# Graph convolution layer followed by a feed-forward with routed low-rank experts

A Trainium2 kernel in raw Bass, and a series of changes to it. Each change is traced through the code, then its result is given.

The kernel first builds slot tables for 5000 edges, grouping them by 79 tiles of 128 nodes, and then runs a software pipeline over the tiles. For each tile the Pool gathers rows of `x` by indirect DMA, the Vector engine normalises them, the Scalar engine makes the high float32r parts, and the Tensor engine sums messages and multiplies by the weights. Edges that do not fit the 128 slots of a tile go through a conditional spill branch that accumulates into `spill_dram`. Each engine runs its own stream, and semaphores whose targets grow with the tile index order the shared buffers `u`, `xg`, `pin`, `pw` and the PSUM banks. Small tick instructions on `tick_pool` stand on the Pool between a wait and the DMA that follows it.

## The inputs

The reference program's inputs, by name, type and shape:

~~~text
x: float32 [10000, 1024]
src: int32 [5000]
dst: int32 [5000]
L0_gnn_W: float32 [1024, 1024]
L0_gnn_b: float32 [1024]
L0_ffn_base_W: float32 [1024, 1024]
L0_ffn_base_b: float32 [1024]
L0_ffn_shared_A: float32 [16, 1024]
L0_ffn_shared_B: float32 [1024, 16]
L0_ffn_routed_A: float32 [6, 16, 1024]
L0_ffn_routed_B: float32 [6, 1024, 16]
L0_ffn_router_W: float32 [6, 1024]
L0_ffn_router_b: float32 [6]
~~~

## The kernel

This version passes the check below. Parts that the changes do not touch are left out, as marked.

~~~python
from contextlib import ExitStack
import concourse.bass as bass
from concourse import mybir
F32 = mybir.dt.float32
F32R = mybir.dt.float32r
BF16 = mybir.dt.bfloat16
I32 = mybir.dt.int32
U32 = mybir.dt.uint32
ALU = mybir.AluOpType
ACT = mybir.ActivationFunctionType
AX = mybir.AxisListType
P = 128
N = 10000
D = 1024
E = 5000
TILES = -(-N // P)
NPAD = TILES * P
CHUNKS = -(-E // P)
EPAD = CHUNKS * P
KB = D // P
HALF = 512
EXPERTS, RANK, TOPK = 6, 16, 2
ROUTED = RANK
LOGITS = RANK * (EXPERTS + 1)
HCOLS = LOGITS + EXPERTS
KLOW = LOGITS + 1
LN_EPS = 1e-5
GATE_EPS = 1e-6
GROUP = HALF // TILES
GROUPS = -(-CHUNKS // GROUP)
SPILLW = D + 1
FAR = 20000
class Chain:
    def __init__(self, sem, per):
        self.sem, self.per, self.tile, self.at = sem, per, 0, 0
    def start(self, tile):
        self.tile, self.at = tile, 0
    def link(self, eng, ins):
        self.at += 1
        ins.then_inc(self.sem, 1)
        eng.wait_ge(self.sem, self.tile * self.per + self.at)
    def end(self):
        assert self.at == self.per, (self.at, self.per)
class Step:
    def __init__(self, k, q):
        self.k, self.q, self.i = k, q, 2 * k + q
    def has(self, a):
        return not isinstance(self.i, int) or 0 <= self.i + a < TILES
    def tile(self, a):
        return self.i + a
    def par(self, a):
        return (self.q + a) % 2
    def half(self, a):
        return self.k + (self.q + a) // 2
def pipeline(eng, body, first, last):
    a, b = 2, TILES - 2
    b -= (b - a) % 2
    for i in range(first, a):
        body(Step(i // 2, i % 2))
    with eng.Fori(a // 2, b // 2) as k:
        body(Step(k, 0))
        body(Step(k, 1))
    for i in range(b, last + 1):
        body(Step(i // 2, i % 2))
def gnn_ffn(nc, x, src, dst, w_t, b, base_t, a_t, b_low, router_b, out, deg_dram, spill_dram):
    with ExitStack() as ctx:
        def sem(name):
            return ctx.enter_context(nc.semaphore(name))
        def bank(name):
            return ctx.enter_context(nc.psum_tensor(name, [P, HALF], F32))
# ... lines 71 to 73 left out
        def place(name, shape, dt, offset=None):
            n = size[dt]
            for s in shape[1:]:
                n *= s
            here = at[0] if offset is None else offset
            if offset is None:
                at[0] += -(-n // 32) * 32
            return nc.alloc_sbuf_tensor_at(name, shape, dt, offset=here), here
        def sb(name, shape, dt, offset=None):
            return place(name, shape, dt, offset)[0]
# ... lines 84 to 101 left out
        y = [sb(f"y{q}", [P, D], F32) for q in range(2)]
        g_hi = sb("g_hi", [P, D], F32R)
        g_lo = sb("g_lo", [P, D], F32R)
        u = sb("u", [P, SPILLW], F32)
        xg = sb("xg", [P, D], F32)
        shared_end = at[0]
        xb = [sb(f"xb{q}", [P, D], F32) for q in range(2)]
# ... lines 109 to 112 left out
        rb_rows = sb("rb_rows", [P, EXPERTS], F32)
        before = sb("before", [P, EXPERTS, EXPERTS], F32)
        slot_row = sb("slot_row", [P, TILES], U32)
        slot_node = sb("slot_node", [P, TILES], F32)
        deg_col = sb("deg_col", [P, TILES], F32)
        tick = sb("tick", [P, 1], F32)
        tick_pool = sb("tick_pool", [P, 1], F32)
        row_now = sb("row_now", [P, 1], U32)
        neg_half = sb("neg_half", [P, 4], F32)
        pin = sb("pin", [P, 4], F32)
        pw = sb("pw", [P, 4], F32)
        st = sb("st", [P, 4, 6], F32)
        mv = sb("mv", [P, 2, 2], F32)
# ... lines 126 to 145 left out
        hs_lo = sb("hs_lo", [KLOW, P], F32R)
        spill_flag = sb("spill_flag", [1, 1], I32)
        spill_row = sb("spill_row", [P, CHUNKS], U32)
        spill_key = sb("spill_key", [P, CHUNKS], F32)
# ... lines 150 to 181 left out
        ctx.enter_context(nc.sbuf_tensor("slab", [P, slab // 4 + 16], F32))
# ... lines 183 to 230 left out
        spill_added, spill_chain, spill_back, spill_pick = (
            sem("spill_added"), sem("spill_chain"), sem("spill_back"), sem("spill_pick"))
        def rows(t):
            return bass.ds(t * P, P)
        block = ctx.enter_context(nc.Block())
        @block.sync
        def _(sp):
            sp.dma_start(src_i[:], src.rearrange("(p c) -> p c", c=CHUNKS)).then_inc(edges_in, 16)
            sp.dma_start(dst_i[:], dst.rearrange("(p c) -> p c", c=CHUNKS)).then_inc(edges_in, 16)
            for k in range(KB):
                sp.dma_start(w_raw[:, k, :], w_t[k * P:(k + 1) * P, :]).then_inc(w_in[k], 16)
            for q in range(2):
                sp.dma_start(xb[q][:], x[q * P:(q + 1) * P, :]).then_inc(x_in[q], 16)
            sp.dma_start(b_rows[:], b.partition_broadcast(P)).then_inc(rows_in, 16)
            sp.dma_start(rb_rows[:], router_b.partition_broadcast(P)).then_inc(rows_in, 16)
            for k in range(KB):
                sp.dma_start(base_raw[:, k, :], base_t[k * P:(k + 1) * P, :]) \
                    .then_inc(base_in[k], 16)
            sp.dma_start(a_raw[:], a_t.rearrange("(k p) n -> p k n", p=P)).then_inc(a_in, 16)
            sp.dma_start(bl_raw[:], b_low).then_inc(bl_in, 16)
            sp.wait_ge(deg_ok, 1)
            sp.dma_start(deg_dram.rearrange("(t p) a -> t (p a)", p=P), deg_t[:]) \
                .then_inc(deg_stored, 16)
            def step(s):
                if s.has(-2):
                    sp.wait_ge(out_ok, 2 * (s.tile(-2) + 1))
                    sp.dma_start(out[rows(s.tile(-2)), :], y[s.par(-2)][:]).then_inc(out_stored, 16)
                if s.has(2):
                    sp.wait_ge(y_ok, 2 * (s.tile(0) + 1))
                    sp.dma_start(xb[s.par(2)][:], x[rows(s.tile(2)), :]) \
                        .then_inc(x_in[s.par(2)], 16)
            pipeline(sp, step, 0, TILES + 1)
            sp.wait_ge(deg_stored, 16)
            sp.wait_ge(out_stored, 16 * TILES)
        @block.gpsimd
        def _(pool):
            nc.gpsimd.memset(ident[:], 0.0).then_inc(zeroed, 1)
            nc.gpsimd.memset(low_b[:], 1.0).then_inc(zeroed, 1)
            nc.gpsimd.memset(before[:], 1.0).then_inc(zeroed, 1)
            nc.gpsimd.iota(iota_i[:], pattern=[[1, P]], base=0, channel_multiplier=0) \
                .then_inc(consts, 1)
            pool.wait_ge(zeroed, 3)
            nc.gpsimd.affine_select(out=ident[:], in_=ident[:], compare_op=ALU.not_equal, fill=1.0,
# ... lines 274 to 276 left out
                                    base=0, pattern=[[1, P]], channel_multiplier=-1) \
                .then_inc(consts, 1)
            nc.gpsimd.affine_select(out=before[:], in_=before[:], compare_op=ALU.is_gt, fill=0.0,
                                    base=0, pattern=[[1, EXPERTS], [-1, EXPERTS]],
                                    channel_multiplier=0).then_inc(consts, 1)
            nc.gpsimd.memset(ones_b[:], 1.0).then_inc(consts, 1)
            nc.gpsimd.memset(tick_pool[:], 1.0)
            nc.gpsimd.memset(ones[:], 1.0).then_inc(consts, 1)
            nc.gpsimd.memset(neg_half[:], -0.5).then_inc(consts, 1)
            nc.gpsimd.memset(pin[:], 1.0).then_inc(consts, 1)
            nc.gpsimd.memset(hs[:], 1.0).then_inc(consts, 1)
            for k in range(KB):
                pool.wait_ge(w_in[k], 16)
# ... lines 290 to 304 left out
                .then_inc(rest_lo_ok, 1)
            def gather(t):
                nc.gpsimd.tensor_copy(row_now[:], slot_row[:, bass.ds(t, 1)]).then_inc(row_copied, 1)
                nc.gpsimd.tensor_copy(pin[:, 2:3], deg_col[:, bass.ds(t, 1)]) \
                    .then_inc(row_copied, 1)
                pool.wait_ge(row_copied, 2 * (t + 1))
                nc.gpsimd.tensor_tensor(tick_pool[:], tick_pool[:], tick_pool[:], ALU.mult)
                nc.gpsimd.indirect_dma_start(
                    xg[:], None, x, bass.IndirectOffsetOnAxis(ap=row_now[:, 0:1], axis=0),
                    bounds_check=N - 1, oob_is_err=False).then_inc(rows_gathered, 16)
                nc.gpsimd.indirect_dma_start(
                    pin[:, 3:4], None, deg_dram,
                    bass.IndirectOffsetOnAxis(ap=row_now[:, 0:1], axis=0),
                    bounds_check=N - 1, oob_is_err=False).then_inc(degs_gathered, 16)
            pool.wait_ge(tables_ok, 1)
            pool.wait_ge(deg_stored, 16)
            spills = pool.value_load(spill_flag[0:1, 0:1], min_val=0, max_val=1)
            with pool.If(spills > 0):
                nc.gpsimd.iota(lane_i[:], pattern=[[0, 1]], base=0, channel_multiplier=1) \
                    .then_inc(spill_low_ok, 1)
                nc.gpsimd.memset(spill_low, 1.0).then_inc(spill_low_ok, 1)
                pool.wait_ge(spill_low_ok, 2)
                nc.gpsimd.affine_select(out=spill_low, in_=spill_low, compare_op=ALU.is_gt,
                                        fill=0.0, base=0, pattern=[[-1, P]],
                                        channel_multiplier=1).then_inc(spill_low_ok, 1)
                nc.gpsimd.memset(spill_ones, 1.0).then_inc(spill_low_ok, 1)
                pool.wait_ge(spill_keys_ok, 1)
                nc.gpsimd.memset(u[:], 0.0).then_inc(spill_zeroed, 1)
                nc.gpsimd.memset(xg[:], 0.0).then_inc(spill_zeroed, 1)
                pool.wait_ge(spill_zeroed, 2)
                with pool.Fori(0, TILES + 1) as t:
                    pool.dma_start(spill_dram[rows(t), :], u[:]).then_inc(spill_zero_ok, 16)
                pool.wait_ge(spill_zero_ok, 16 * (TILES + 1))
                pool.wait_ge(deg_stored, 16)
                with pool.Fori(0, CHUNKS) as c:
                    nc.gpsimd.tensor_copy(row_now[:], spill_row[:, bass.ds(c, 1)]) \
                        .then_inc(spill_copied, 1)
                    pool.wait_ge(spill_copied, c + 1)
                    nc.gpsimd.tensor_tensor(tick_pool[:], tick_pool[:], tick_pool[:], ALU.mult)
                    nc.gpsimd.indirect_dma_start(
                        xg[:], None, x, bass.IndirectOffsetOnAxis(ap=row_now[:, 0:1], axis=0),
                        bounds_check=N - 1, oob_is_err=False).then_inc(spill_in, 16)
                    nc.gpsimd.indirect_dma_start(
                        pin[:, 3:4], None, deg_dram,
                        bass.IndirectOffsetOnAxis(ap=row_now[:, 0:1], axis=0),
                        bounds_check=N - 1, oob_is_err=False).then_inc(spill_deg_in, 16)
                    pool.wait_ge(spill_deg_in, 16 * (c + 1))
                    pool.wait_ge(spill_var_ok, c + 1)
                    nc.gpsimd.tensor_tensor(pw[:], pin[:], neg_half[:], ALU.pow) \
                        .then_inc(spill_pow_ok, 1)
                    pool.wait_ge(spill_sum_ok, 2 * (c + 1))
                    nc.gpsimd.tensor_tensor(tick_pool[:], tick_pool[:], tick_pool[:], ALU.mult)
                    nc.gpsimd.indirect_dma_start(
                        spill_dram, bass.IndirectOffsetOnAxis(ap=target[:, 0:1], axis=0), u[:],
                        None, bounds_check=NPAD + P - 1, oob_is_err=True, compute_op=ALU.add) \
                        .then_inc(spill_added, 16)
                    pool.wait_ge(spill_added, 16 * (c + 1))
            nc.gpsimd.memset(xg[:], 0.0).then_inc(consts, 1)
            pool.wait_ge(consts, 10)
            gather(0)
            def step(s):
                if s.has(1):
                    n = s.tile(1)
                    pool.wait_ge(degs_gathered, 16 * (n + 1))
                    pool.wait_ge(stats_ok, n + 1)
                    if not (isinstance(n, int) and n == 0):
                        pool.wait_ge(scales_ok, n)
                        pool.wait_ge(sum_done, n)
                    nc.gpsimd.tensor_tensor(pw[:], pin[:], neg_half[:], ALU.pow) \
                        .then_inc(rstd_ok, 1)
                    pool.wait_ge(self_ok, 2 * (n + 1))
                    nc.gpsimd.tensor_tensor(tick_pool[:], tick_pool[:], tick_pool[:], ALU.mult)
                    with pool.If(spills > 0):
                        pool.dma_start(u[:], spill_dram[rows(n), :], accum_op=ALU.add) \
                            .then_inc(spill_back, 16)
                        pool.wait_ge(spill_back, 16 * (n + 1))
                    pool.sem_inc(self_full, 1)
                if s.has(2):
                    f = s.tile(2)
                    pool.wait_ge(g_hi_ok, f)
                    pool.wait_ge(g_lo_ok, 2 * f)
                    pool.wait_ge(rstd_ok, f)
                    gather(f)
                if s.has(0):
                    c = s.tile(0)
                    pool.wait_ge(ystats_ok, c + 1)
                    nc.gpsimd.tensor_tensor(rstdy[:], piny[:], neg_half[:, 0:1], ALU.pow) \
                        .then_inc(rstdy_ok, 1)
            pipeline(pool, step, -1, TILES - 1)
        @block.scalar
        def _(act):
            for k in range(KB):
                act.wait_ge(w_in[k], 16)
                nc.scalar.activation(w_hi[:, k, :], w_raw[:, k, :], ACT.Copy).then_inc(w_hi_ok, 1)
            for k in range(KB):
                act.wait_ge(base_in[k], 16)
                nc.scalar.activation(base_hi[:, k, :], base_raw[:, k, :], ACT.Copy) \
                    .then_inc(rest_hi_ok, 1)
            act.wait_ge(a_in, 16)
            nc.scalar.activation(a_hi[:], a_raw[:], ACT.Copy).then_inc(rest_hi_ok, 1)
            act.wait_ge(bl_in, 16)
            nc.scalar.activation(bl_hi[:], bl_raw[:], ACT.Copy).then_inc(rest_hi_ok, 1)
            def prepare(s):
                n = s.tile(1)
                first = isinstance(n, int) and n == 0
                act.wait_ge(scales_ok, n + 1)
                if not first:
                    act.wait_ge(ut_done, 2 * n)
                nc.scalar.activation(u[:, 0:D], xb[s.par(1)][:], ACT.Identity,
                                     bias=shift[:, 0:1], scale=scale[:, 0:1]).then_inc(self_ok, 1)
                nc.scalar.activation(u[:, D:D + 1], dis[s.par(1)][:], ACT.Copy) \
                    .then_inc(self_ok, 1)
                act.wait_ge(g_ok, n + 1)
                if not first:
                    act.wait_ge(sum_done, n)
                nc.scalar.activation(g_hi[:], xg[:], ACT.Copy).then_inc(g_hi_ok, 1)
            def step(s):
                if s.has(1):
                    prepare(s)
                if s.has(-1):
                    p = s.tile(-1)
                    for h in range(2):
                        act.wait_ge(zt_done, 2 * p + h + 1)
                        if h == 0 and s.has(-2):
                            act.wait_ge(second_done, 2 * p)
                        nc.scalar.activation(z_hi[:, 4 * h:4 * h + 4, :],
                                             bt[h][:].rearrange("p (k n) -> p k n", n=P),
                                             ACT.Copy).then_inc(z_hi_ok, 1)
                    act.wait_ge(logits_ok, p + 1)
                    nc.scalar.activation(ex[:], lg[:], ACT.Exp, accum_out=ex_sum[:]) \
                        .then_inc(exp_ok, 1)
                if s.has(1):
                    n = s.tile(1)
                    for h in range(2):
                        act.wait_ge(ut_done, 2 * n + h + 1)
                        if h == 0 and s.has(0):
                            act.wait_ge(first_done, 2 * n)
                        nc.scalar.activation(u_hi[:, 4 * h:4 * h + 4, :],
                                             bt[h][:].rearrange("p (k n) -> p k n", n=P),
                                             ACT.Copy).then_inc(u_hi_ok, 1)
                if s.has(-1):
                    p = s.tile(-1)
                    act.wait_ge(hst_done, p + 1)
                    nc.scalar.activation(hs_hi[:], bm[0:KLOW, 0:P], ACT.Copy).then_inc(hs_hi_ok, 1)
            pipeline(act, step, -1, TILES)
        @block.tensor
        def _(pe):
            pe.wait_ge(hot_ok, 1)
            pe.wait_ge(consts, 9)
            for c in range(CHUNKS):
                last = nc.tensor.matmul(bo[0][0:TILES, c:c + 1], hot_tile[:, c, :], ones_b[:],
                                        start=True, stop=True)
            last.then_inc(counts_done, 1)
            pe.wait_ge(hot_ok, 2)
            for c in range(CHUNKS):
                nc.tensor.matmul(bh[0:TILES, 0:P], hot_tile[:, c, :], hot_local[:, c, :],
                                 start=(c == 0), stop=(c == CHUNKS - 1)).then_inc(deg_done, 1)
            for c in range(CHUNKS):
                nc.tensor.matmul(bm[:, 0:TILES], hot_local[:, c, :], hot_tile[:, c, :],
                                 start=(c == 0), stop=(c == CHUNKS - 1)).then_inc(deg_done, 1)
            pe.wait_ge(carry_ok, 1)
            banks = [bt[0], bt[1], bg[0], bg[1]]
            for g in range(GROUPS):
                c0, c1 = g * GROUP, min((g + 1) * GROUP, CHUNKS)
                if g >= len(banks):
                    pe.wait_ge(prefix_used, g - len(banks) + 1)
                ps = banks[g % len(banks)][:, 0:(c1 - c0) * TILES]
                nc.tensor.matmul(ps, low_b[:], hot_tile[:, c0:c1, :].rearrange("p c t -> p (c t)"),
                                 start=True, stop=False)
                pe.wait_ge(consts_cast, 2)
                nc.tensor.matmul(ps, ones_rows[:],
                                 carry[:, c0:c1, :].rearrange("p c t -> p (c t)"),
                                 start=False, stop=True).then_inc(prefix_done, 1)
            pe.wait_ge(slots_hot_ok, 1)
            for c in range(CHUNKS):
                last = nc.tensor.matmul(bo[1][:, 0:3 * TILES], hot_slot[:, c, :],
                                        slot_vals[:, c, :, :].rearrange("p v t -> p (v t)"),
                                        start=(c == 0), stop=(c == CHUNKS - 1))
            last.then_inc(slots_done, 1)
            pe.wait_ge(max_ok, 1)
            nc.tensor.transpose(bo[0][0:1, 0:P], pos_max[:], ident[:]).then_inc(max_done, 1)
            pe.wait_ge(tables_ok, 1)
            spills = pe.value_load(spill_flag[0:1, 0:1], min_val=0, max_val=1)
            with pe.If(spills > 0):
                pe.wait_ge(spill_low_ok, 4)
                with pe.Fori(0, CHUNKS) as c:
                    pe.wait_ge(spill_diag_ok, c + 1)
                    nc.tensor.matmul(bm[:, 0:P], spill_ones, spill_diag, start=True, stop=True) \
                        .then_inc(spill_keys_done, 1)
                    pe.wait_ge(spill_v_ok, c + 1)
                    pe.wait_ge(spill_same_ok, c + 1)
                    for h in range(2):
                        nc.tensor.matmul(bt[h][:], same, u[:, h * HALF:(h + 1) * HALF],
                                         start=True, stop=True)
                    nc.tensor.matmul(bh[:, 0:1], same, u[:, D:D + 1], start=True, stop=True) \
                        .then_inc(spill_sum_done, 1)
            def product(ps, hi, lo, m_hi, m_lo, n, ends):
                for k in range(KB):
                    nc.tensor.matmul(ps, hi[:, k, :], m_hi[:, k, n], start=(k == 0), stop=False)
                    nc.tensor.matmul(ps, hi[:, k, :], m_lo[:, k, n], start=False, stop=False)
                    last = nc.tensor.matmul(ps, lo[:, k, :], m_hi[:, k, n], start=False,
                                            stop=(ends and k == KB - 1))
                return last
            def transposes(of, done):
                for h in range(2):
                    for k in range(4):
                        last = nc.tensor.transpose(bt[h][:, k * P:(k + 1) * P],
                                                   of[:, (4 * h + k) * P:(4 * h + k + 1) * P],
                                                   ident[:])
                    last.then_inc(done, 1)
            def step(s):
                if s.has(0):
                    c = s.tile(0)
                    pe.wait_ge(u_hi_ok, 2 * (c + 1))
                    pe.wait_ge(u_lo_ok, 2 * (c + 1))
                    if not s.has(-1):
                        pe.wait_ge(w_hi_ok, KB)
                        pe.wait_ge(w_lo_ok, KB)
                    else:
                        pe.wait_ge(y_ok, 2 * c)
                    product(bg[0][:], u_hi, u_lo, w_hi, w_lo, slice(0, HALF), True) \
                        .then_inc(first_done, 1)
                if s.has(-1):
                    p = s.tile(-1)
                    pe.wait_ge(z_ok, p + 1)
                    transposes(z, zt_done)
                if s.has(0):
                    product(bg[1][:], u_hi, u_lo, w_hi, w_lo, slice(HALF, D), True) \
                        .then_inc(first_done, 1)
                if s.has(-1):
                    p = s.tile(-1)
# ... lines 536 to 544 left out
                if s.has(1):
                    n = s.tile(1)
                    pe.wait_ge(g_hi_ok, n + 1)
                    pe.wait_ge(g_lo_ok, 2 * (n + 1))
                    if s.has(-2):
                        pe.wait_ge(hs_lo_ok, s.tile(-1))
# ... lines 551 to 554 left out
                    nc.tensor.matmul(bm[:, HALF - 2:HALF - 1], sel[:].bitcast(F32), pw[:, 3:4],
                                     start=True, stop=True).then_inc(sum_done, 1)
                if s.has(-1):
                    if s.has(-2):
                        pe.wait_ge(out_ok, 2 * s.tile(-1))
                    product(bo[0][:], z_hi, z_lo, base_hi, base_lo, slice(0, HALF), False)
                if s.has(1):
                    pe.wait_ge(u_ok, s.tile(1) + 1)
                    transposes(u, ut_done)
                if s.has(-1):
                    p = s.tile(-1)
                    pe.wait_ge(hs_ok, p + 1)
                    nc.tensor.transpose(bm[0:KLOW, 0:P], hs[:], ident[:]).then_inc(hst_done, 1)
                    product(bo[1][:], z_hi, z_lo, base_hi, base_lo, slice(HALF, D), False)
                    pe.wait_ge(hs_hi_ok, p + 1)
# ... lines 570 to 578 left out
        def _(dve):
            edge = Chain(edge_chain, 10 ** 6)
            edge.start(0)
            def link(ins):
                edge.link(dve, ins)
# ... lines 584 to 594 left out
            def hot(o, of, width):
                return nc.vector.tensor_tensor(
                    o, of.unsqueeze(2).to_broadcast([P, CHUNKS, width]),
                    iota[:, 0:width].unsqueeze(1).to_broadcast([P, CHUNKS, width]), ALU.is_equal)
# ... lines 599 to 647 left out
            nc.vector.tensor_scalar(spill_flag[:], pos_max[0:1, :], float(P), None, ALU.is_ge) \
                .then_inc(tables_ok, 1)
            dve.wait_ge(tables_ok, 1)
            spills = dve.value_load(spill_flag[0:1, 0:1], min_val=0, max_val=1)
            with dve.If(spills > 0):
# ... lines 653 to 657 left out
                link(nc.vector.tensor_scalar(pos[:], pos[:], float(P), None, ALU.is_ge))
                dve.wait_ge(spill_low_ok, 4)
                link(nc.vector.tensor_copy(lane[:], lane_i[:]))
                link(nc.vector.tensor_scalar(parts[:, 1, :], parts[:, 1, :], lane[:], 1.0, ALU.add,
# ... lines 662 to 669 left out
                with dve.Fori(0, CHUNKS) as c:
                    spill.start(c)
                    spill.link(dve, nc.vector.tensor_copy(key_now[:], spill_key[:, bass.ds(c, 1)]))
                    nc.vector.tensor_scalar(spill_diag, ident[:], key_now[:], None, ALU.mult) \
                        .then_inc(spill_diag_ok, 1)
                    dve.wait_ge(spill_in, 16 * (c + 1))
                    for h in range(2):
# ... lines 677 to 684 left out
                    spill.link(dve, nc.vector.tensor_tensor(scale[:, 1:2], pw[:, 1:2], pw[:, 3:4],
                                                            ALU.mult))
                    nc.vector.tensor_scalar(u[:, 0:D], xg[:], mv[:, 1, 0:1], scale[:, 1:2],
                                            ALU.subtract, ALU.mult)
                    nc.vector.tensor_copy(u[:, D:D + 1], pw[:, 3:4]).then_inc(spill_v_ok, 1)
                    dve.wait_ge(spill_keys_done, c + 1)
                    nc.vector.tensor_scalar(same, bm[:, 0:P], key_now[:], None, ALU.is_equal) \
                        .then_inc(spill_same_ok, 1)
                    dve.wait_ge(spill_same_ok, c + 1)
                    spill.link(dve, nc.vector.tensor_tensor(spill_diag, same, spill_low, ALU.mult))
                    spill.link(dve, nc.vector.tensor_reduce(earlier[:], spill_diag, AX.X, ALU.add))
                    spill.end()
                    pick = Chain(spill_pick, 5)
# ... lines 698 to 707 left out
                    nc.vector.tensor_scalar(target[:], key_now[:], lane[:], float(NPAD), ALU.add,
                                            ALU.add).then_inc(spill_sum_ok, 1)
                    dve.wait_ge(spill_sum_done, c + 1)
                    for h in range(2):
                        nc.vector.tensor_copy(u[:, h * HALF:(h + 1) * HALF], bt[h][:])
                    pick.link(dve, nc.vector.tensor_copy(u[:, D:D + 1], bh[:, 0:1]))
                    pick.end()
                    nc.vector.memset(tick[:], 0.0).then_inc(spill_sum_ok, 1)
            prep = Chain(prep_chain, 6)
            sums_c = Chain(sum_chain, 1)
            yc = Chain(y_chain, 3)
            route = Chain(route_chain, 12)
            def prepare(s):
                n = s.tile(1)
                prep.start(n)
                xt = xb[s.par(1)]
                dve.wait_ge(x_in[s.par(1)], 16 * (s.half(1) + 1))
                for h in range(2):
                    prep.link(dve, nc.vector.bn_stats(st[:, h, :], xt[:, h * HALF:(h + 1) * HALF]))
                dve.wait_ge(rows_gathered, 16 * (n + 1))
                for h in range(2):
                    prep.link(dve, nc.vector.bn_stats(st[:, 2 + h, :],
                                                      xg[:, h * HALF:(h + 1) * HALF]))
                nc.vector.memset(tick[:], 0.0)
                nc.vector.bn_aggr(mv[:, 0, :], st[:, 0:2, :].rearrange("p a b -> p (a b)"))
                prep.link(dve, nc.vector.bn_aggr(mv[:, 1, :],
                                                 st[:, 2:4, :].rearrange("p a b -> p (a b)")))
                nc.vector.tensor_scalar(pin[:, 0:2], mv[:, :, 1], LN_EPS, None, ALU.add) \
                    .then_inc(stats_ok, 1)
                dve.wait_ge(rstd_ok, n + 1)
                if s.has(0):
                    dve.wait_ge(self_ok, 2 * n)
                prep.link(dve, nc.vector.tensor_tensor(scale[:], pw[:, 0:2], pw[:, 2:4], ALU.mult))
                nc.vector.tensor_copy(dis[s.par(1)][:], pw[:, 2:3])
                nc.vector.scalar_tensor_tensor(shift[:], mv[:, :, 0], -1.0, scale[:], ALU.mult,
                                               ALU.mult).then_inc(scales_ok, 1)
                prep.end()
                dve.wait_ge(scales_ok, n + 1)
                nc.vector.tensor_scalar(xg[:], xg[:], scale[:, 1:2], shift[:, 1:2], ALU.mult,
                                        ALU.add).then_inc(g_ok, 1)
                if s.has(0):
                    dve.wait_ge(sum_done, n)
                nc.vector.tensor_scalar(sel[:], iota[:], slot_node[:, bass.ds(n, 1)], None,
                                        ALU.is_equal).then_inc(g_lo_ok, 1)
                dve.wait_ge(g_hi_ok, n + 1)
                nc.vector.tensor_tensor(g_lo[:], xg[:], g_hi[:].bitcast(F32), ALU.subtract) \
                    .then_inc(g_lo_ok, 1)
            def low_parts(s, a, hi, lo, hi_ok, lo_ok):
                for h in range(2):
                    dve.wait_ge(hi_ok, 2 * s.tile(a) + h + 1)
                    nc.vector.tensor_tensor(lo[:, 4 * h:4 * h + 4, :],
                                            bt[h][:].rearrange("p (k n) -> p k n", n=P),
                                            hi[:, 4 * h:4 * h + 4, :].bitcast(F32),
                                            ALU.subtract).then_inc(lo_ok, 1)
            def finish(s):
                t = s.tile(-2)
                for h in range(2):
                    half = slice(h * HALF, (h + 1) * HALF)
                    dve.wait_ge(second_done, 2 * t + h + 1)
                    yh = y[s.par(-2)][:, half]
                    nc.vector.tensor_tensor(yh, bo[h][:], yh, ALU.add).then_inc(out_ok, 1)
            def make_y(s):
                c = s.tile(0)
                yc.start(c)
                if s.has(-2):
                    dve.wait_ge(out_stored, 16 * (c - 1))
                for h in range(2):
                    half = slice(h * HALF, (h + 1) * HALF)
                    dve.wait_ge(first_done, 2 * c + h + 1)
                    nc.vector.scalar_tensor_tensor(y[s.par(0)][:, half], bg[h][:], dis[s.par(0)][:],
                                                   xb[s.par(0)][:, half], ALU.mult, ALU.add) \
                        .then_inc(y_ok, 1)
                    dve.wait_ge(y_ok, 2 * c + h + 1)
                    yc.link(dve, nc.vector.bn_stats(sty[:, h, :], y[s.par(0)][:, half]))
                nc.vector.memset(tick[:], 0.0)
                yc.link(dve, nc.vector.bn_aggr(mvy[:], sty[:].rearrange("p a b -> p (a b)")))
                nc.vector.tensor_scalar(piny[:], mvy[:, 1:2], LN_EPS, None, ALU.add) \
                    .then_inc(ystats_ok, 1)
                yc.end()
            def make_z(s):
                c = s.tile(0)
                dve.wait_ge(rstdy_ok, c + 1)
                nc.vector.tensor_scalar(z[:], y[s.par(0)][:], mvy[:, 0:1], rstdy[:], ALU.subtract,
                                        ALU.mult).then_inc(z_ok, 1)
            def choose(s):
                p = s.tile(-1)
# ... lines 794 to 818 left out
                nc.vector.tensor_scalar(wt[:], wt[:], wt_sum[:], None, ALU.mult) \
                    .then_inc(route_last, 1)
                nc.vector.tensor_copy(hs[:, 0:ROUTED], bh[:, 0:ROUTED])
                dve.wait_ge(route_last, p + 1)
                nc.vector.tensor_tensor(
                    hs[:, ROUTED:LOGITS].rearrange("p (e r) -> p e r", r=RANK),
                    bh[:, ROUTED:LOGITS].rearrange("p (e r) -> p e r", r=RANK),
                    wt[:].unsqueeze(2).to_broadcast([P, EXPERTS, RANK]), ALU.mult) \
                    .then_inc(hs_ok, 1)
            def add_sum(s):
                n = s.tile(1)
                sums_c.start(n)
                dve.wait_ge(self_full, n + 1)
                dve.wait_ge(sum_done, n + 1)
                sums_c.link(dve, nc.vector.tensor_scalar(
                    ds[:], bm[:, HALF - 2:HALF - 1], u[:, D:D + 1], dis[s.par(1)][:], ALU.add,
                    ALU.mult))
                for h in range(2):
                    half = slice(h * HALF, (h + 1) * HALF)
                    ins = nc.vector.tensor_tensor(u[:, half], bt[h][:], u[:, half], ALU.add)
                ins.then_inc(u_ok, 1)
                nc.vector.scalar_tensor_tensor(xb[s.par(1)][:], b_rows[:], ds[:], xb[s.par(1)][:],
                                               ALU.mult, ALU.add).then_inc(xb_ok, 1)
                sums_c.end()
            def step(s):
                if s.has(-2):
                    finish(s)
                if s.has(1):
                    prepare(s)
                if s.has(-1):
                    low_parts(s, -1, z_hi, z_lo, z_hi_ok, z_lo_ok)
                if s.has(0):
                    dve.wait_ge(xb_ok, s.tile(0) + 1)
                    make_y(s)
                if s.has(-1):
                    choose(s)
                if s.has(1):
                    if not s.has(0):
                        dve.wait_ge(rows_in, 32)
                    add_sum(s)
                if s.has(0):
                    make_z(s)
                if s.has(1):
                    low_parts(s, 1, u_hi, u_lo, u_hi_ok, u_lo_ok)
                if s.has(-1):
                    p = s.tile(-1)
                    dve.wait_ge(hs_hi_ok, p + 1)
                    nc.vector.tensor_tensor(hs_lo[:], bm[0:KLOW, 0:P], hs_hi[:].bitcast(F32),
                                            ALU.subtract).then_inc(hs_lo_ok, 1)
            pipeline(dve, step, -1, TILES + 1)
def kernel(x, src, dst, L0_gnn_W, L0_gnn_b, L0_ffn_base_W, L0_ffn_base_b, L0_ffn_shared_A,
           L0_ffn_shared_B, L0_ffn_routed_A, L0_ffn_routed_B, L0_ffn_router_W, L0_ffn_router_b):
    import numpy as np
    import concourse.bacc as bacc
    from concourse.bass_utils import run_bass_kernel_spmd
    def padded(a, n, fill):
        p = np.full((n,) + a.shape[1:], fill, a.dtype)
        p[:a.shape[0]] = a
        return p
# ... lines 878 to 894 left out
    aps = [nc.dram_tensor(n, v.shape, mybir.dt.from_np(v.dtype), kind="ExternalInput").ap()
           for n, v in arrays.items()]
    out = nc.dram_tensor("out", (NPAD, D), F32, kind="ExternalOutput").ap()
    deg = nc.dram_tensor("deg", (NPAD, 1), F32).ap()
    spill = nc.dram_tensor("spill", (NPAD + P, SPILLW), F32).ap()
# ... lines 900 to 903 left out
~~~

## The check

Each version is built for the chip and then run in the instruction-level simulator with its race detector on. The run must end, and the outputs must be finite and agree with the reference within bounds. A version can fail by a data race (a PSUM bank conflict among them), a semaphore race, a deadlock, NaN or inf, wrong values, a read of memory that it has not written, or a refusal by the build. The simulator fills memory that was never written with NaN and refuses most reads of bytes that still belong to an earlier tile.

## Change 1, to the kernel above

~~~diff
--- before.py
+++ after.py
@@ -280,7 +280,6 @@
                                     base=0, pattern=[[1, EXPERTS], [-1, EXPERTS]],
                                     channel_multiplier=0).then_inc(consts, 1)
             nc.gpsimd.memset(ones_b[:], 1.0).then_inc(consts, 1)
-            nc.gpsimd.memset(tick_pool[:], 1.0)
             nc.gpsimd.memset(ones[:], 1.0).then_inc(consts, 1)
             nc.gpsimd.memset(neg_half[:], -0.5).then_inc(consts, 1)
             nc.gpsimd.memset(pin[:], 1.0).then_inc(consts, 1)
@@ -308,7 +307,7 @@
                 nc.gpsimd.tensor_copy(pin[:, 2:3], deg_col[:, bass.ds(t, 1)]) \
                     .then_inc(row_copied, 1)
                 pool.wait_ge(row_copied, 2 * (t + 1))
-                nc.gpsimd.tensor_tensor(tick_pool[:], tick_pool[:], tick_pool[:], ALU.mult)
+                nc.gpsimd.tensor_tensor(tick_pool[:], neg_half[:, 0:1], neg_half[:, 0:1], ALU.mult)
                 nc.gpsimd.indirect_dma_start(
                     xg[:], None, x, bass.IndirectOffsetOnAxis(ap=row_now[:, 0:1], axis=0),
                     bounds_check=N - 1, oob_is_err=False).then_inc(rows_gathered, 16)
@@ -340,7 +339,7 @@
                     nc.gpsimd.tensor_copy(row_now[:], spill_row[:, bass.ds(c, 1)]) \
                         .then_inc(spill_copied, 1)
                     pool.wait_ge(spill_copied, c + 1)
-                    nc.gpsimd.tensor_tensor(tick_pool[:], tick_pool[:], tick_pool[:], ALU.mult)
+                    nc.gpsimd.tensor_tensor(tick_pool[:], neg_half[:, 0:1], neg_half[:, 0:1], ALU.mult)
                     nc.gpsimd.indirect_dma_start(
                         xg[:], None, x, bass.IndirectOffsetOnAxis(ap=row_now[:, 0:1], axis=0),
                         bounds_check=N - 1, oob_is_err=False).then_inc(spill_in, 16)
@@ -353,7 +352,7 @@
                     nc.gpsimd.tensor_tensor(pw[:], pin[:], neg_half[:], ALU.pow) \
                         .then_inc(spill_pow_ok, 1)
                     pool.wait_ge(spill_sum_ok, 2 * (c + 1))
-                    nc.gpsimd.tensor_tensor(tick_pool[:], tick_pool[:], tick_pool[:], ALU.mult)
+                    nc.gpsimd.tensor_tensor(tick_pool[:], neg_half[:, 0:1], neg_half[:, 0:1], ALU.mult)
                     nc.gpsimd.indirect_dma_start(
                         spill_dram, bass.IndirectOffsetOnAxis(ap=target[:, 0:1], axis=0), u[:],
                         None, bounds_check=NPAD + P - 1, oob_is_err=True, compute_op=ALU.add) \
@@ -372,19 +371,21 @@
                         pool.wait_ge(sum_done, n)
                     nc.gpsimd.tensor_tensor(pw[:], pin[:], neg_half[:], ALU.pow) \
                         .then_inc(rstd_ok, 1)
-                    pool.wait_ge(self_ok, 2 * (n + 1))
-                    nc.gpsimd.tensor_tensor(tick_pool[:], tick_pool[:], tick_pool[:], ALU.mult)
-                    with pool.If(spills > 0):
-                        pool.dma_start(u[:], spill_dram[rows(n), :], accum_op=ALU.add) \
-                            .then_inc(spill_back, 16)
-                        pool.wait_ge(spill_back, 16 * (n + 1))
-                    pool.sem_inc(self_full, 1)
                 if s.has(2):
                     f = s.tile(2)
                     pool.wait_ge(g_hi_ok, f)
                     pool.wait_ge(g_lo_ok, 2 * f)
                     pool.wait_ge(rstd_ok, f)
                     gather(f)
+                if s.has(1):
+                    n = s.tile(1)
+                    pool.wait_ge(self_ok, 2 * (n + 1))
+                    nc.gpsimd.tensor_tensor(tick_pool[:], neg_half[:, 0:1], neg_half[:, 0:1], ALU.mult)
+                    with pool.If(spills > 0):
+                        pool.dma_start(u[:], spill_dram[rows(n), :], accum_op=ALU.add) \
+                            .then_inc(spill_back, 16)
+                        pool.wait_ge(spill_back, 16 * (n + 1))
+                    pool.sem_inc(self_full, 1)
                 if s.has(0):
                     c = s.tile(0)
                     pool.wait_ge(ystats_ok, c + 1)
@@ -407,6 +408,10 @@
             def prepare(s):
                 n = s.tile(1)
                 first = isinstance(n, int) and n == 0
+                act.wait_ge(g_ok, n + 1)
+                if not first:
+                    act.wait_ge(sum_done, n)
+                nc.scalar.activation(g_hi[:], xg[:], ACT.Copy).then_inc(g_hi_ok, 1)
                 act.wait_ge(scales_ok, n + 1)
                 if not first:
                     act.wait_ge(ut_done, 2 * n)
@@ -414,13 +419,7 @@
                                      bias=shift[:, 0:1], scale=scale[:, 0:1]).then_inc(self_ok, 1)
                 nc.scalar.activation(u[:, D:D + 1], dis[s.par(1)][:], ACT.Copy) \
                     .then_inc(self_ok, 1)
-                act.wait_ge(g_ok, n + 1)
-                if not first:
-                    act.wait_ge(sum_done, n)
-                nc.scalar.activation(g_hi[:], xg[:], ACT.Copy).then_inc(g_hi_ok, 1)
             def step(s):
-                if s.has(1):
-                    prepare(s)
                 if s.has(-1):
                     p = s.tile(-1)
                     for h in range(2):
@@ -430,6 +429,9 @@
                         nc.scalar.activation(z_hi[:, 4 * h:4 * h + 4, :],
                                              bt[h][:].rearrange("p (k n) -> p k n", n=P),
                                              ACT.Copy).then_inc(z_hi_ok, 1)
+                if s.has(1):
+                    prepare(s)
+                if s.has(-1):
                     act.wait_ge(logits_ok, p + 1)
                     nc.scalar.activation(ex[:], lg[:], ACT.Exp, accum_out=ex_sum[:]) \
                         .then_inc(exp_ok, 1)
@@ -717,7 +719,7 @@
             sums_c = Chain(sum_chain, 1)
             yc = Chain(y_chain, 3)
             route = Chain(route_chain, 12)
-            def prepare(s):
+            def prepare_scales(s):
                 n = s.tile(1)
                 prep.start(n)
                 xt = xb[s.par(1)]
@@ -745,6 +747,8 @@
                 dve.wait_ge(scales_ok, n + 1)
                 nc.vector.tensor_scalar(xg[:], xg[:], scale[:, 1:2], shift[:, 1:2], ALU.mult,
                                         ALU.add).then_inc(g_ok, 1)
+            def prepare_low(s):
+                n = s.tile(1)
                 if s.has(0):
                     dve.wait_ge(sum_done, n)
                 nc.vector.tensor_scalar(sel[:], iota[:], slot_node[:, bass.ds(n, 1)], None,
@@ -844,9 +848,11 @@
                 if s.has(-2):
                     finish(s)
                 if s.has(1):
-                    prepare(s)
+                    prepare_scales(s)
                 if s.has(-1):
                     low_parts(s, -1, z_hi, z_lo, z_hi_ok, z_lo_ok)
+                if s.has(1):
+                    prepare_low(s)
                 if s.has(0):
                     dve.wait_ge(xb_ok, s.tile(0) + 1)
                     make_y(s)
~~~

The change makes every Pool tick read neg_half instead of tick_pool, drops the tick_pool memset, moves gather ahead of the self_ok wait, and reorders prepare in the Scalar and Vector streams around the z copies. Two things are to be checked: whether successive writes of tick_pool by gather and the self_full block are ordered, and whether every wait in the new order can be met.

At the Pool's first step `n` is 0 and `f` is 1. The `pw` power raises `rstd_ok`; then `gather(1)` issues two copies that take `row_copied` from 2 to 4, waits for 4, and its tick writes `tick_pool` with no increment. Next come `pool.wait_ge(self_ok, 2 * (n + 1))` and another tick into the same column. `self_ok` reaches 2 through Scalar's two writes of `u`, which follow `scales_ok`, which follows the `rstd_ok` raised before `gather(1)`. The `row_copied` wait reaches only the copies. No wait covers the first tick, so the two writes are unordered.

The waits themselves can be met. `g_hi_ok` now rises in Scalar's `prepare` before `u` is written, and `g_lo_ok` rises in `prepare_low`; in the printed lines `self_full` is awaited only in `add_sum`, later in the Vector step. `low_parts` needs the z copies, which Scalar issues before `prepare`.

Both ticks store 0.25 and no printed line reads `tick_pool`, so a chip's numbers would not change. The race rule alone is broken.

Verdict: it fails with a data race.

Result: the version failed with a data race.

~~~text
RaceCondition: Single-core race (core 0)
WRITE(tick_pool_84) without proper synchronization with prior op WRITE(tick_pool_84) which is Pool instruction #45, but this WRITE is only synchronized with Pool instructions through #44.
Prior Instruction I-415 :  PL TensorTensor wait:S[row_copied]>=4 out=[dt.float32@tick_pool_84_set:[[1, 128], [1, 1]]] in=[dt.float32@neg_half_86_set:[[4, 128], [1, 1]], dt.float32@neg_half_86_set:[[4, 128], [1, 1]]] op=AluOpType.mult 
Current Instruction I-423 :  PL TensorTensor wait:S[self_ok]>=2 out=[dt.float32@tick_pool_84_set:[[1, 128], [1, 1]]] in=[dt.float32@neg_half_86_set:[[4, 128], [1, 1]], dt.float32@neg_half_86_set:[[4, 128], [1, 1]]] op=AluOpType.mult 
~~~

## Change 2, to the kernel above

~~~diff
--- before.py
+++ after.py
@@ -372,6 +372,14 @@
                         pool.wait_ge(sum_done, n)
                     nc.gpsimd.tensor_tensor(pw[:], pin[:], neg_half[:], ALU.pow) \
                         .then_inc(rstd_ok, 1)
+                if s.has(2):
+                    f = s.tile(2)
+                    pool.wait_ge(g_hi_ok, f)
+                    pool.wait_ge(g_lo_ok, 2 * f)
+                    pool.wait_ge(rstd_ok, f)
+                    gather(f)
+                if s.has(1):
+                    n = s.tile(1)
                     pool.wait_ge(self_ok, 2 * (n + 1))
                     nc.gpsimd.tensor_tensor(tick_pool[:], tick_pool[:], tick_pool[:], ALU.mult)
                     with pool.If(spills > 0):
@@ -430,6 +438,9 @@
                         nc.scalar.activation(z_hi[:, 4 * h:4 * h + 4, :],
                                              bt[h][:].rearrange("p (k n) -> p k n", n=P),
                                              ACT.Copy).then_inc(z_hi_ok, 1)
+                if s.has(1):
+                    prepare(s)
+                if s.has(-1):
                     act.wait_ge(logits_ok, p + 1)
                     nc.scalar.activation(ex[:], lg[:], ACT.Exp, accum_out=ex_sum[:]) \
                         .then_inc(exp_ok, 1)
~~~

The change inserts a second gather block in the Pool's step, ahead of its self_ok wait and self_full increment, and inserts a call of prepare in the Scalar step after the z_hi copies. Two things are to be checked: whether self_ok and g_hi_ok rise per tile by exactly what their waiters count, and whether gather's waits on g_hi_ok and g_lo_ok can be met before self_full is raised.

Scalar's `step` keeps its opening `prepare(s)` and gains a second one, so each tile adds 4 to `self_ok` and 2 to `g_hi_ok`, where waiters count 2 and 1. At the first step `n` is 0 and `s.has(-1)` is false, so the calls run back to back. The first writes `u[:, 0:D]`, then `u[:, D:D + 1]`, then `g_hi`. The second waits only for `scales_ok` at 1, already met, and writes `u[:, 0:D]` again. Between them stands the wait for `g_ok`, which follows `scales_ok` and not `self_ok`. Nothing shows that the first write has finished: a data race on `u`.

The inserted gather can start before `self_full`, since `g_hi_ok` and `g_lo_ok` rise in the two `prepare` bodies, before `add_sum`.

Further faults come later. The old gather block remains, and the inserted one puts an uncovered tick before the next. The doubled `self_ok` also frees `add_sum` while the second call rewrites `u`, which would harm a chip. Both need `g_lo_ok` or the Tensor sum, which follow `g_hi_ok`; Scalar's second write needs neither.

Verdict: it fails with a data race.

Result: the version failed with a data race.

~~~text
RaceCondition: Single-core race (core 0)
WRITE(u_70) without proper synchronization with prior op WRITE(u_70) which is Activation instruction #19, but this WRITE is only synchronized with Activation instructions through #18.
Prior Instruction I-763 : ACT Activation wait:S[scales_ok]>=1 out=[dt.float32@u_70_set:[[1025, 128], [1, 1024]]] in=[dt.float32@xb0_72_set:[[1024, 128], [1, 1024]], dt.float32@shift_92_set:[[2, 128], [1, 1]], dt.float32@scale_91_set:[[2, 128], [1, 1]], 0] func=ActivationFunctionType.Identity  update:S[self_ok]++1
[cut]
~~~

## Change 3, to the kernel above

This one passes the check and is taken as given; later changes start from it.

~~~diff
--- before.py
+++ after.py
@@ -116,7 +116,7 @@
         slot_node = sb("slot_node", [P, TILES], F32)
         deg_col = sb("deg_col", [P, TILES], F32)
         tick = sb("tick", [P, 1], F32)
-        tick_pool = sb("tick_pool", [P, 1], F32)
+        tick_pool = sb("tick_pool", [P, 4], F32)
         row_now = sb("row_now", [P, 1], U32)
         neg_half = sb("neg_half", [P, 4], F32)
         pin = sb("pin", [P, 4], F32)
@@ -264,6 +264,9 @@
             sp.wait_ge(out_stored, 16 * TILES)
         @block.gpsimd
         def _(pool):
+            def carry_wait(n):
+                nc.gpsimd.tensor_tensor(tick_pool[:, n:n + 1], neg_half[:, 0:1],
+                                        neg_half[:, 0:1], ALU.mult)
             nc.gpsimd.memset(ident[:], 0.0).then_inc(zeroed, 1)
             nc.gpsimd.memset(low_b[:], 1.0).then_inc(zeroed, 1)
             nc.gpsimd.memset(before[:], 1.0).then_inc(zeroed, 1)
@@ -280,7 +283,6 @@
                                     base=0, pattern=[[1, EXPERTS], [-1, EXPERTS]],
                                     channel_multiplier=0).then_inc(consts, 1)
             nc.gpsimd.memset(ones_b[:], 1.0).then_inc(consts, 1)
-            nc.gpsimd.memset(tick_pool[:], 1.0)
             nc.gpsimd.memset(ones[:], 1.0).then_inc(consts, 1)
             nc.gpsimd.memset(neg_half[:], -0.5).then_inc(consts, 1)
             nc.gpsimd.memset(pin[:], 1.0).then_inc(consts, 1)
@@ -308,7 +310,7 @@
                 nc.gpsimd.tensor_copy(pin[:, 2:3], deg_col[:, bass.ds(t, 1)]) \
                     .then_inc(row_copied, 1)
                 pool.wait_ge(row_copied, 2 * (t + 1))
-                nc.gpsimd.tensor_tensor(tick_pool[:], tick_pool[:], tick_pool[:], ALU.mult)
+                carry_wait(0)
                 nc.gpsimd.indirect_dma_start(
                     xg[:], None, x, bass.IndirectOffsetOnAxis(ap=row_now[:, 0:1], axis=0),
                     bounds_check=N - 1, oob_is_err=False).then_inc(rows_gathered, 16)
@@ -372,19 +374,21 @@
                         pool.wait_ge(sum_done, n)
                     nc.gpsimd.tensor_tensor(pw[:], pin[:], neg_half[:], ALU.pow) \
                         .then_inc(rstd_ok, 1)
-                    pool.wait_ge(self_ok, 2 * (n + 1))
-                    nc.gpsimd.tensor_tensor(tick_pool[:], tick_pool[:], tick_pool[:], ALU.mult)
-                    with pool.If(spills > 0):
-                        pool.dma_start(u[:], spill_dram[rows(n), :], accum_op=ALU.add) \
-                            .then_inc(spill_back, 16)
-                        pool.wait_ge(spill_back, 16 * (n + 1))
-                    pool.sem_inc(self_full, 1)
                 if s.has(2):
                     f = s.tile(2)
                     pool.wait_ge(g_hi_ok, f)
                     pool.wait_ge(g_lo_ok, 2 * f)
                     pool.wait_ge(rstd_ok, f)
                     gather(f)
+                if s.has(1):
+                    n = s.tile(1)
+                    pool.wait_ge(self_ok, 2 * (n + 1))
+                    carry_wait(3)
+                    with pool.If(spills > 0):
+                        pool.dma_start(u[:], spill_dram[rows(n), :], accum_op=ALU.add) \
+                            .then_inc(spill_back, 16)
+                        pool.wait_ge(spill_back, 16 * (n + 1))
+                    pool.sem_inc(self_full, 1)
                 if s.has(0):
                     c = s.tile(0)
                     pool.wait_ge(ystats_ok, c + 1)
@@ -407,6 +411,10 @@
             def prepare(s):
                 n = s.tile(1)
                 first = isinstance(n, int) and n == 0
+                act.wait_ge(g_ok, n + 1)
+                if not first:
+                    act.wait_ge(sum_done, n)
+                nc.scalar.activation(g_hi[:], xg[:], ACT.Copy).then_inc(g_hi_ok, 1)
                 act.wait_ge(scales_ok, n + 1)
                 if not first:
                     act.wait_ge(ut_done, 2 * n)
@@ -414,13 +422,7 @@
                                      bias=shift[:, 0:1], scale=scale[:, 0:1]).then_inc(self_ok, 1)
                 nc.scalar.activation(u[:, D:D + 1], dis[s.par(1)][:], ACT.Copy) \
                     .then_inc(self_ok, 1)
-                act.wait_ge(g_ok, n + 1)
-                if not first:
-                    act.wait_ge(sum_done, n)
-                nc.scalar.activation(g_hi[:], xg[:], ACT.Copy).then_inc(g_hi_ok, 1)
             def step(s):
-                if s.has(1):
-                    prepare(s)
                 if s.has(-1):
                     p = s.tile(-1)
                     for h in range(2):
@@ -430,6 +432,9 @@
                         nc.scalar.activation(z_hi[:, 4 * h:4 * h + 4, :],
                                              bt[h][:].rearrange("p (k n) -> p k n", n=P),
                                              ACT.Copy).then_inc(z_hi_ok, 1)
+                if s.has(1):
+                    prepare(s)
+                if s.has(-1):
                     act.wait_ge(logits_ok, p + 1)
                     nc.scalar.activation(ex[:], lg[:], ACT.Exp, accum_out=ex_sum[:]) \
                         .then_inc(exp_ok, 1)
@@ -717,7 +722,7 @@
             sums_c = Chain(sum_chain, 1)
             yc = Chain(y_chain, 3)
             route = Chain(route_chain, 12)
-            def prepare(s):
+            def prepare_scales(s):
                 n = s.tile(1)
                 prep.start(n)
                 xt = xb[s.par(1)]
@@ -745,6 +750,8 @@
                 dve.wait_ge(scales_ok, n + 1)
                 nc.vector.tensor_scalar(xg[:], xg[:], scale[:, 1:2], shift[:, 1:2], ALU.mult,
                                         ALU.add).then_inc(g_ok, 1)
+            def prepare_low(s):
+                n = s.tile(1)
                 if s.has(0):
                     dve.wait_ge(sum_done, n)
                 nc.vector.tensor_scalar(sel[:], iota[:], slot_node[:, bass.ds(n, 1)], None,
@@ -844,9 +851,11 @@
                 if s.has(-2):
                     finish(s)
                 if s.has(1):
-                    prepare(s)
+                    prepare_scales(s)
                 if s.has(-1):
                     low_parts(s, -1, z_hi, z_lo, z_hi_ok, z_lo_ok)
+                if s.has(1):
+                    prepare_low(s)
                 if s.has(0):
                     dve.wait_ge(xb_ok, s.tile(0) + 1)
                     make_y(s)
~~~

## Change 4, on top of change 3

~~~diff
--- before.py
+++ after.py
@@ -342,7 +342,7 @@
                     nc.gpsimd.tensor_copy(row_now[:], spill_row[:, bass.ds(c, 1)]) \
                         .then_inc(spill_copied, 1)
                     pool.wait_ge(spill_copied, c + 1)
-                    nc.gpsimd.tensor_tensor(tick_pool[:], tick_pool[:], tick_pool[:], ALU.mult)
+                    carry_wait(1)
                     nc.gpsimd.indirect_dma_start(
                         xg[:], None, x, bass.IndirectOffsetOnAxis(ap=row_now[:, 0:1], axis=0),
                         bounds_check=N - 1, oob_is_err=False).then_inc(spill_in, 16)
@@ -355,7 +355,7 @@
                     nc.gpsimd.tensor_tensor(pw[:], pin[:], neg_half[:], ALU.pow) \
                         .then_inc(spill_pow_ok, 1)
                     pool.wait_ge(spill_sum_ok, 2 * (c + 1))
-                    nc.gpsimd.tensor_tensor(tick_pool[:], tick_pool[:], tick_pool[:], ALU.mult)
+                    carry_wait(2)
                     nc.gpsimd.indirect_dma_start(
                         spill_dram, bass.IndirectOffsetOnAxis(ap=target[:, 0:1], axis=0), u[:],
                         None, bounds_check=NPAD + P - 1, oob_is_err=True, compute_op=ALU.add) \
~~~

The change replaces the two remaining self-multiplying ticks of the spill loop with carry_wait(1) and carry_wait(2), which read neg_half and write one column each. Two things are to be checked: whether neg_half is written before those ticks read it, given that the wait on consts comes later, and whether repeated writes of one column across loop iterations are ordered.

`nc.gpsimd.memset(neg_half[:], -0.5)` writes all four columns and stands in the Pool's stream before the spill branch. In trip `c`, `carry_wait(1)` follows `pool.wait_ge(spill_copied, c + 1)`, and the copies that reach that count are issued after the memset. The Trainium skill's GPSIMD page says that each core starts an instruction after finishing its share of the one before, and that completion needs all eight cores. A finished copy therefore means a finished memset, without the later wait on `consts`. `carry_wait(2)` stands further down the same trip, so the same wait covers it.

There are `CHUNKS` = 40 trips. In trip `c + 1` the wait asks for `c + 2` on `spill_copied`, and the copy that supplies it is issued after both ticks of trip `c`. Both earlier writes, to columns 1 and 2, are finished before either column is written again. `gather` uses column 0 and the step's tick column 3, so no other tick touches these columns.

No tick reads `tick_pool` any more. With `spills` at 0 neither changed line runs.

Verdict: it passes the check.

Result: the version passed the check.
